# A change to a kernel

A Trainium2 kernel in Tile for eight cores. Each change is traced through the code before it is run; then its result is given, and at the end why.

## The inputs

From the reference program:

~~~python
kernel_name = 'mk_conv_preact_d1_conv_nhwc128_6d1b78'
_drawn_inputs = setup_float32
def setup_float32(seed: int = 0):
    np.random.seed(seed)
    _w = jnp.asarray
    def _rec_inputs():
        import jax
        import jax.numpy as jnp
        _gk = jax.random.key(0)
        x = -0.000125 + 0.9999 * jax.random.normal(jax.random.fold_in(_gk, 1), (16, 64, 256, 128), jnp.float32)
        return x
    x = _rec_inputs()
    def _L0_conv_setup():
        import jax, jax.numpy as jnp
        import numpy as np
        NUM_HEAD = 2
        key = jax.random.key(0)
        k1, k2, k3 = jax.random.split(key, 3)
        B, G, L, C = (16, 64, 256, 128)
        x = jax.random.normal(k1, (B, G, L, C), dtype=jnp.float32)
        W_qkv = jax.random.normal(k2, (3 * C, C), dtype=jnp.float32) * C ** (-0.5)
        b_qkv = jax.random.normal(k3, (3 * C,), dtype=jnp.float32) * 0.02
        return {'x': x, 'W_qkv': W_qkv, 'b_qkv': b_qkv}
    _L0_conv_all = _L0_conv_setup()
    _L0_conv_in = {k: v for k, v in _L0_conv_all.items() if k in ('W_qkv', 'b_qkv', )}
    del _L0_conv_all
    return {
        "x": x,
        "L0_conv_W_qkv": _L0_conv_in["W_qkv"],
        "L0_conv_b_qkv": _L0_conv_in["b_qkv"],
    }
def setup_float32(seed=0):
    import zlib
    import numpy as np
    out = dict(_drawn_inputs(seed))
    spreads = {}
    factors = {}
    for name, (base, spread) in spreads.items():
        noise = np.random.default_rng([zlib.crc32(name.encode()), seed]).standard_normal(out[name].shape)
        drawn = base * np.exp(spread * noise) if base else spread * noise
        out[name] = jnp.asarray(drawn.astype(out[name].dtype))
    for name, factor in factors.items():
        out[name] = (out[name] * factor).astype(out[name].dtype)
    return out
def setup_inputs():
    return {k: jnp.asarray(v).astype(jnp.bfloat16) for k, v in setup_float32(0).items()}
~~~

## The kernel

This version passes the check below.

~~~python
import concourse.bass as bass
import concourse.tile as tile
from concourse import mybir
from concourse.libnrt import PhysicalAddress, get_dma_mask_from_physical, logical_to_physical_core_id
from concourse.masks import make_identity
F32 = mybir.dt.float32
BF = mybir.dt.bfloat16
ALU = mybir.AluOpType
ACTF = mybir.ActivationFunctionType
AX = mybir.AxisListType
NC = 8
G8 = [list(range(NC))]
NBATCH = 16
GPC = 8
S = 6
V_BUFS = 3
N_UNITS = NBATCH * GPC // 2
rounds = [(0, 1), (1, 2)] + [(u, u + 2) for u in range(2, N_UNITS - 2, 2)] + [(62, 63), (63, 64)]
round_of = {u: r for r, (lo, hi) in enumerate(rounds) for u in range(lo, hi)}
STAT_GROUPS = [[0], [1, 2], [3]] + [[b, b + 1] for b in range(4, NBATCH, 2)]
def input_shard_spec():
    return {}
def kernel(tc, ins, outs):
    nc = tc.nc
    x, W, bqkv = ins["x"], ins["L0_conv_W_qkv"], ins["L0_conv_b_qkv"]
    out = outs[0]
    B, G, L, C = x.shape
    scale = float(C) ** -0.5
    xv = x.rearrange("b g (p j) c -> b p g (j c)", j=2)
    ov = out.rearrange("b g (p j) c -> b p g (j c)", j=2)
    import contextlib
    with contextlib.ExitStack() as st:
        const = st.enter_context(tc.sbuf_pool(name="const", bufs=1))
        work = st.enter_context(tc.sbuf_pool(name="work", bufs=3))
        spool = st.enter_context(tc.sbuf_pool(name="spool", bufs=1))
        small = st.enter_context(tc.sbuf_pool(name="small", bufs=2))
        ps_s = st.enter_context(tc.psum_pool(name="ps_s", bufs=2))
        ps_o = st.enter_context(tc.psum_pool(name="ps_o", bufs=1))
        ps_a = st.enter_context(tc.psum_pool(name="ps_a", bufs=2))
        w_sb = const.tile([128, 3, 128], BF, name="w_sb")
        nc.scalar.dma_start(out=w_sb[:], in_=W.rearrange("(t d) c -> d t c", t=3))
        b_sb = const.tile([3, 128], BF, name="b_sb")
        nc.scalar.dma_start(out=b_sb[:], in_=bqkv.rearrange("(t d) -> t d", t=3))
        bv_row = const.tile([1, 128], BF, name="bv_row")
        nc.scalar.dma_start(out=bv_row[:], in_=bqkv[256:384].rearrange("(o d) -> o d", o=1))
        pid = nc.sync.snap(nc.sync.partition_id())
        g0 = nc.sync.snap(pid * GPC)
        xs = [const.tile([128, GPC, 256], BF, name=f"x{b}") for b in range(NBATCH)]
        for h in range(4):
            nc.sync.dma_start(out=xs[0][:, 2 * h:2 * h + 2, :], in_=xv[0][:, bass.ds(g0 + 2 * h, 2), :])
        is0 = nc.sync.snap(pid == 0)
        def load(b):
            nc.sync.dma_start(out=xs[b][:], in_=xv[b][:, bass.ds(g0, GPC), :])
        load(1)
        load(2)
        def gated_load(b):
            nc.vector.memset(xs[b][0:1, 0, 0:2], 0.0)
            load(b)
        warm = const.tile([128, 512], BF, name="warm")
        nc.vector.memset(warm[:], 0.0)
        ident = const.tile([128, 128], BF, name="ident")
        make_identity(nc, ident[:])
        identf = const.tile([128, 128], F32, name="identf")
        nc.vector.tensor_copy(identf[:], ident[:])
        blk = const.tile([128, 128], F32, name="blk")
        nc.vector.reduce_sum(
            blk[:, 0:32], ident[:].rearrange("p (g e) -> p g e", e=4), axis=AX.X)
        blk2 = const.tile([128, 32, 4], F32, name="blk2")
        nc.vector.tensor_copy(blk2[:], blk[:, 0:32].unsqueeze(2).to_broadcast([128, 32, 4]))
        n_el = float(4 * G * L)
        sel = const.tile([2 * NC, 2], F32, name="sel")
        nc.vector.reduce_sum(sel[:], identf[0:2 * NC, 0:2 * NC].rearrange("p (r t) -> p t r", t=2), axis=AX.X)
        nc.vector.tensor_scalar(sel[:], sel[:], 1.0 / n_el, None, op0=ALU.mult)
        diag = const.tile([128, 64], F32, name="diag")
        nc.vector.tensor_tensor(diag[:], identf[:, 0:64], identf[:, 64:128], op=ALU.add)
        ones_c = const.tile([128, 1], BF, name="ones_c")
        nc.vector.memset(ones_c[:], 1.0)
        ones_r = const.tile([1, 128], BF, name="ones_r")
        nc.vector.memset(ones_r[:], 1.0)
        mhalf = const.tile([128, 16], F32, name="mhalf")
        nc.gpsimd.memset(mhalf[:], -0.5)
        vbufs = []
        for i in range(V_BUFS):
            v = const.tile([128, 4, 2, 65], BF, name=f"v{i}")
            nc.gpsimd.memset(v[:, :, :, 64:65], 1.0)
            vbufs.append(v)
        wT = const.tile([128, 3, 128], BF, name="wT")
        bT = const.tile([128, 3], F32, name="bT")
        bv = const.tile([128, 128], F32, name="bv")
        def prepare_weights():
            pw = ps_a.tile([128, 1024], BF, name="pa", tag="pa")
            for t in range(3):
                nc.tensor.transpose(pw[:, t * 128:(t + 1) * 128], w_sb[:, t, :], ident[:])
            nc.vector.tensor_copy(wT[:].rearrange("p t d -> p (t d)"), pw[:, 0:384])
            pb = ps_a.tile([128, 1024], BF, name="pa", tag="pa")
            nc.tensor.transpose(pb[:, 0:3], b_sb[:], ident[0:3, 0:3])
            nc.vector.tensor_copy(bT[:], pb[:, 0:3])
            pbv = ps_a.tile([128, 512], F32, name="pa", tag="pa")
            nc.tensor.matmul(pbv[:, 0:128], lhsT=ones_r[:], rhs=bv_row[:], start=True, stop=True)
            nc.vector.tensor_copy(bv[:], pbv[:, 0:128])
        mv = const.tile([128, NBATCH, 2], F32, name="mv")
        acc = ps_o.tile([128, 2, 512], F32, name="acc")
        xt = acc[:].rearrange("p n f -> p (n f)").bitcast(BF).rearrange("p (n f) -> p n f", n=2)[:, :, 768:1024]
        SG = {}
        group_of = {b: gi for gi, bs in enumerate(STAT_GROUPS) for b in bs}
        def gram_pe(b, h):
            n = GPC
            for k in range(n):
                kk = h * n + k
                ch = xs[b][:, kk // 2, (kk % 2) * 128:(kk % 2) * 128 + 128]
                for e in range(2):
                    half = ch[:, e * 64:e * 64 + 64]
                    nc.tensor.matmul(acc[e * 64:e * 64 + 64, h, 260:324], lhsT=half, rhs=half, start=(k == 0), stop=(k == n - 1), skip_group_check=True)
                for e in range(2):
                    half = ch[:, e * 64:e * 64 + 64]
                    nc.tensor.matmul(acc[e * 64:e * 64 + 64, h, 324:325], lhsT=half, rhs=ones_c[:], start=False, stop=(k == n - 1), skip_group_check=True)
        def gram_dve(b, h):
            sm = small.tile([128, 2], F32, name="sm", bufs=4)
            dg = small.tile([128, 64], F32, name="dg")
            nc.vector.tensor_tensor(dg[:], acc[:, h, 260:324], diag[:], op=ALU.mult)
            nc.vector.tensor_copy(sm[:, 0:1], acc[:, h, 324:325])
            nc.vector.reduce_sum(sm[:, 1:2], dg[:], axis=AX.X)
            SG["sm", b, h] = sm
        def group_pe(b):
            sms = [SG.pop(("sm", b, h)) for h in range(2)]
            pst = ps_a.tile([128, 512], F32, name="pa", tag="pa")
            for h in range(2):
                nc.tensor.matmul(pst[0:2, 0:128], lhsT=sms[h][:], rhs=blk2[:].rearrange("p g e -> p (g e)"), start=(h == 0), stop=(h == 1))
            SG["pst", b] = pst
        def group_dve(b):
            gi = group_of[b]
            bs = STAT_GROUPS[gi]
            nb, i = len(bs), bs.index(b)
            if i == 0:
                SG["mine", gi] = spool.tile([2, nb, 128], F32, name=f"mine{gi}", tag=f"mine{nb}")
                SG["every", gi] = spool.tile([2 * NC, nb, 128], F32, name=f"every{gi}", tag=f"every{nb}")
            nc.vector.tensor_copy(SG["mine", gi][:, i, :], SG.pop(("pst", b))[0:2, 0:128])
        def send_stats(gi):
            mine, every = SG["mine", gi], SG["every", gi]
            with tc.collective(replica_groups=G8, shared_outs=[every[:]], sems=1, stream="stat") as cc:
                inc = cc.remote_dma_broadcast_einops(
                    every[:].rearrange("p n f -> p (n f)"), mine[:].rearrange("p n f -> p (n f)"),
                    remote_sem=cc.sems[0], repeat="R p f -> S (R p) f")
                cc.wait_inc(cc.sems[0], inc, acquire=[every[:]])
        def stats_pe(gi):
            every, bs = SG["every", gi], STAT_GROUPS[gi]
            for i in range(len(bs)):
                nc.tensor.matmul(acc[:, 1, 330 + 2 * i:332 + 2 * i], lhsT=every[:, i, :], rhs=sel[:], start=True, stop=True)
        def stats_fin(gi):
            bs = STAT_GROUPS[gi]
            nb = len(bs)
            m = small.tile([128, nb, 2], F32, name="m", tag=f"m{nb}")
            nc.vector.tensor_copy(m[:].rearrange("p n t -> p (n t)"), acc[:, 1, 330:330 + 2 * nb])
            eng = nc.gpsimd
            var = small.tile([128, nb], F32, name="var", tag=f"var{nb}")
            eng.tensor_tensor(var[:], m[:, :, 0], m[:, :, 0], op=ALU.mult)
            eng.tensor_tensor(var[:], m[:, :, 1], var[:], op=ALU.subtract)
            eng.tensor_scalar(var[:], var[:], 0.0, 1e-5, op0=ALU.max, op1=ALU.add)
            eng.tensor_tensor(mv[:, bs[0]:bs[0] + nb, 1], var[:], mhalf[:, 0:nb], op=ALU.pow)
            eng.tensor_copy(mv[:, bs[0]:bs[0] + nb, 0], m[:, :, 0])
        def finish_stats(gi):
            stats_pe(gi)
            stats_fin(gi)
        rz_all = const.tile([128, N_UNITS, 8], F32, name="rz_all")
        T = {}
        def tr(u):
            if u >= N_UNITS:
                return
            b, p = u // 4, u % 4
            for i in range(4):
                nc.tensor.transpose(xt[:, i // 2, (i % 2) * 128:(i % 2) * 128 + 128], xs[b][:, 2 * p + i // 2, (i % 2) * 128:(i % 2) * 128 + 128], ident[:])
        def norm(u):
            if u >= N_UNITS:
                return
            b = u // 4
            xn = work.tile([128, 512], BF, name="xn")
            nc.vector.tensor_scalar(xn[:].rearrange("p (n f) -> p n f", n=2), xt, mv[:, b, 0:1], mv[:, b, 1:2], op0=ALU.subtract, op1=ALU.mult)
            T["xn", u] = xn
        def k_pe(u):
            if u >= N_UNITS:
                return
            pk = ps_a.tile([128, 512], F32, name="pa", tag="pa")
            nc.tensor.matmul(pk[:], lhsT=wT[:, 1, :], rhs=T["xn", u][:], start=True, stop=True)
            T["pk", u] = pk
        def q_pe(u):
            if u >= N_UNITS:
                return
            pq = ps_a.tile([128, 512], F32, name="pa", tag="pa")
            nc.tensor.matmul(pq[:], lhsT=wT[:, 0, :], rhs=T["xn", u][:], start=True, stop=True)
            T["pq", u] = pq
        def k_act(u):
            if u >= N_UNITS:
                return
            k = work.tile([128, 512], BF, name="k")
            nc.scalar.activation(k[:], T.pop(("pk", u))[:], ACTF.Identity, bias=bT[:, 1:2])
            T["k", u] = k
        def q_dve(u):
            if u >= N_UNITS:
                return
            q = work.tile([128, 512], BF, name="q")
            nc.vector.tensor_scalar(q[:], T.pop(("pq", u))[:], bT[:, 0:1], None, op0=ALU.add)
            T["q", u] = q
        def v_pe(u):
            if u >= N_UNITS:
                return
            xn = T.pop(("xn", u))
            pv = ps_a.tile([128, 512], F32, name="pa", tag="pa")
            for i in range(4):
                nc.tensor.matmul(pv[:, i * 128:(i + 1) * 128], lhsT=xn[:, i * 128:(i + 1) * 128], rhs=wT[:, 2, :], start=True, stop=True)
            T["pv", u] = pv
        def v_dve(u):
            if u >= N_UNITS:
                return
            v = vbufs[u % V_BUFS]
            nc.vector.tensor_tensor(
                v[:, :, :, 0:64], T.pop(("pv", u))[:].rearrange("p (i h c) -> p i h c", i=4, h=2),
                bv[:].rearrange("p (o h c) -> p o h c", o=1, h=2).to_broadcast([128, 4, 2, 64]), op=ALU.add)
        def score(u, n):
            if u >= N_UNITS:
                return
            q, k = T["q", u], T["k", u]
            s = ps_s.tile([128, 2, 2, 256], F32, name="s")
            for m in range(2):
                for h in range(2):
                    nc.tensor.matmul(
                        s[:, h, m, :], lhsT=k[h * 64:h * 64 + 64, n * 256 + m * 128:n * 256 + m * 128 + 128],
                        rhs=q[h * 64:h * 64 + 64, n * 256:n * 256 + 256], start=True, stop=True)
            T["s", u, n] = s
        def expo(u, n):
            if u >= N_UNITS:
                return
            p = work.tile([128, 2, 2, 256], BF, name="p", bufs=4)
            nc.scalar.activation(p[:], T.pop(("s", u, n))[:], ACTF.Exp, scale=scale)
            T["p", u, n] = p
        def attend(u, n):
            if not 0 <= u < N_UNITS:
                return
            p, v = T.pop(("p", u, n)), vbufs[u % V_BUFS]
            for j in range(2):
                for h in range(2):
                    g = j * 2 + h
                    for m in range(2):
                        nc.tensor.matmul(
                            acc[:, n, g * 65:g * 65 + 65], lhsT=p[:, h, m, j * 128:j * 128 + 128],
                            rhs=v[:, n * 2 + m, h, :], start=(m == 0), stop=(m == 1))
        ov4 = acc[:, :, 0:260].rearrange("p n (g e) -> p n g e", e=65)
        def rz_of(u):
            return rz_all[:, u, :].rearrange("p (n g o) -> p n g o", n=2, o=1)
        def recip(u):
            if 0 <= u < N_UNITS:
                nc.vector.reciprocal(rz_of(u), ov4[:, :, :, 64:65])
        def divide(u):
            if 0 <= u < N_UNITS:
                t = work.tile([128, 2, 4, 64], F32, name="t", bufs=4)
                nc.vector.tensor_tensor(t[:], ov4[:, :, :, 0:64], rz_of(u).to_broadcast([128, 2, 4, 64]), op=ALU.mult)
                T["t", u] = t
        def residual(u):
            if not 0 <= u < N_UNITS:
                return
            b, pr = u // 4, u % 4
            r = round_of[u]
            lo = rounds[r][0]
            if u == lo:
                T["ot", r] = work.tile([128, 1024], BF, name="ot", bufs=4)
            if u == N_UNITS - 1:
                check_range(len(CHUNKS) - 1)
                nc.vector.memset(T["ot", r][:, 513:514], 1.0)
                nc.vector.tensor_reduce(T["ot", r][:, 512:513], okc[:], axis=AX.X, op=ALU.min)
            o_t = T["ot", r]
            nc.gpsimd.tensor_tensor(
                o_t[:, (u - lo) * 512:(u - lo + 1) * 512], T.pop(("t", u))[:].rearrange("p n g c -> p (n g c)"),
                xs[b][:, 2 * pr:2 * pr + 2, :].rearrange("p n f -> p (n f)"), op=ALU.add)
            if u == rounds[r][1] - 1:
                send_round(r, T["ot", r])
        recv = [[const.tile([128, 1024], BF, name=f"recv{s}_{k}") for k in range(NC - 1)] for s in range(S)]
        last_recv = recv[(len(rounds) - 1) % S]
        for t in last_recv:
            nc.gpsimd.memset(t[:, 512:514], 1.0)
        CHUNKS = [(0, 32), (32, 56), (56, 64)]
        okc = const.tile([128, len(CHUNKS)], F32, name="okc")
        def check_range(i):
            lo, hi = CHUNKS[i]
            z = rz_all[:, lo:hi, :].rearrange("p u e -> p (u e)")
            n = (hi - lo) * 8
            ge = small.tile([128, 256], F32, name="ge", bufs=1)
            nc.vector.tensor_scalar(ge[:, 0:n], z, 1e-25, None, op0=ALU.is_ge)
            nc.vector.scalar_tensor_tensor(ge[:, 0:n], z, 1e25, ge[:, 0:n], op0=ALU.is_le, op1=ALU.mult)
            nc.vector.tensor_reduce(okc[:, i:i + 1], ge[:, 0:n], axis=AX.X, op=ALU.min)
        piggy = {}
        def send_round(r, o_t):
            lo, hi = rounds[r]
            gi = piggy.get(r)
            stat = [SG["every", gi][:]] if gi is not None else []
            b, p0, w = lo // 4, lo % 4, (hi - lo) * 512
            rs = recv[r % S]
            with tc.collective(replica_groups=G8, shared_outs=[t[:] for t in rs] + stat, sems=1 + len(stat), stream=f"d{r % 2}", alternate_barrier_sems=True) as cc:
                if stat:
                    mine, every = SG["mine", gi], SG["every", gi]
                    inc = cc.remote_dma_broadcast_einops(
                        every[:].rearrange("p n f -> p (n f)"), mine[:].rearrange("p n f -> p (n f)"),
                        remote_sem=cc.sems[1], repeat="R p f -> S (R p) f")
                    cc.wait_inc(cc.sems[1], inc, acquire=stat)
                for arm in tc.SwitchCoreId([mybir.EngineType.Pool], n=128):
                    rank = arm.logical % NC
                    if rank == 0:
                        cc.wait_entry_barrier(synchronizes=[t[:] for t in rs])
                        n = 0
                        for lg in range(1, NC):
                            src = logical_to_physical_core_id(arm.logical + lg, 0, trn_type="TRN2")
                            n += bin(get_dma_mask_from_physical(src, arm.pa.phys)).count("1")
                        cc.wait_inc(cc.sems[0], n, acquire=[t[:] for t in rs])
                    else:
                        root = logical_to_physical_core_id(arm.logical - rank, 0, trn_type="TRN2")
                        mask = get_dma_mask_from_physical(arm.pa.phys, root)
                        sw = w + (2 if r == len(rounds) - 1 else 0)
                        cc.remote_dma(rs[rank - 1][:, 0:sw], o_t[:, 0:sw], remote_sem=cc.sems[0],
                                      pid=PhysicalAddress.from_phys(root).pnc, routing_id=arm.pa.rid, dma_engine_mask=mask)
            ng = 2 * (hi - lo)
            step = min(ng, 4)
            for k in range(NC):
                src = (o_t if k == 0 else rs[k - 1])[:, 0:w].rearrange("p (n f) -> p n f", f=256)
                gs = k * GPC + 2 * p0
                for i in range(0, ng, step):
                    nc.sync.dma_start(out=ov[b][:, gs + i:gs + i + step, :], in_=src[:, i:i + step, :], cond=is0)
        ET = mybir.EngineType
        pe_todo, dve_todo, end_todo = {}, {}, {}
        def at(todo, u, f, *args):
            todo.setdefault(u, []).append(lambda: f(*args))
        def plan(gi, halves, at_unit, fin):
            (r,) = [i for i, (lo, hi) in enumerate(rounds) if hi == at_unit]
            piggy[r] = gi
            for b, (h0, h1) in zip(STAT_GROUPS[gi], halves):
                for h, u in enumerate((h0, h1)):
                    at(pe_todo, u, gram_pe, b, h)
                    at(dve_todo, u + 1, gram_dve, b, h)
                at(end_todo, h1 + 2, group_pe, b)
                at(end_todo, h1 + 2, group_dve, b)
            at(end_todo, fin, stats_pe, gi)
            at(end_todo, fin, stats_fin, gi)
        plan(2, [(0, 1)], 4, 7)
        plan(3, [(2, 3), (4, 5)], 8, 11)
        plan(4, [(6, 7), (9, 11)], 14, 18)
        plan(5, [(14, 16), (18, 20)], 24, 27)
        plan(6, [(22, 24), (26, 28)], 32, 35)
        plan(7, [(30, 32), (34, 36)], 40, 43)
        plan(8, [(38, 40), (42, 44)], 48, 51)
        at(dve_todo, 53, check_range, 0)
        at(dve_todo, 58, check_range, 1)
        loads = {u: u + 11 for u in range(NBATCH - 11)}
        def warm_up(n):
            wp = ps_s.tile([128, 2, 2, 256], F32, name="s")
            for _ in range(n):
                nc.tensor.matmul(wp[:, 0, :, :].rearrange("p m l -> p (m l)"), lhsT=warm[:, 0:128], rhs=warm[:], start=True, stop=True)
        with tc.manual_schedule(engines={ET.PE, ET.Activation, ET.DVE, ET.Pool}):
            warm_up(10)
            gram_pe(0, 0)
            gram_pe(0, 1)
            warm_up(2)
            gram_dve(0, 0)
            gram_dve(0, 1)
            group_pe(0)
            group_dve(0)
            send_stats(0)
            for b in range(3, 7):
                gated_load(b)
            prepare_weights()
            tr(0)
            gram_pe(1, 0)
            gram_pe(1, 1)
            gram_dve(1, 0)
            gram_dve(1, 1)
            warm_up(2)
            group_pe(1)
            group_dve(1)
            gram_pe(2, 0)
            gram_pe(2, 1)
            gram_dve(2, 0)
            gram_dve(2, 1)
            warm_up(2)
            group_pe(2)
            group_dve(2)
            warm_up(2)
            finish_stats(0)
            send_stats(1)
            warm_up(4)
            norm(0)
            for b in range(7, 11):
                gated_load(b)
            k_pe(0)
            q_pe(0)
            k_act(0)
            tr(1)
            q_dve(0)
            norm(1)
            score(0, 0)
            v_pe(0)
            tr(2)
            v_dve(0)
            k_pe(1)
            q_pe(1)
            k_act(1)
            norm(2)
            q_dve(1)
            tr(3)
            for u in range(N_UNITS + 1):
                if u == 1:
                    finish_stats(1)
                if u in loads:
                    gated_load(loads[u])
                attend(u - 1, 1)
                k_pe(u + 2)
                score(u, 1)
                q_pe(u + 2)
                expo(u, 0)
                recip(u - 1)
                norm(u + 3)
                divide(u - 1)
                for f in dve_todo.get(u, ()):
                    f()
                residual(u - 1)
                k_act(u + 2)
                q_dve(u + 2)
                score(u + 1, 0)
                v_pe(u + 1)
                tr(u + 4)
                v_dve(u + 1)
                attend(u, 0)
                expo(u, 1)
                for todo in (pe_todo, end_todo):
                    for f in todo.get(u, ()):
                        f()
        fl = ps_a.tile([128, 512], F32, name="pa", tag="pa")
        flags = [T["ot", len(rounds) - 1]] + last_recv
        for i, t in enumerate(flags):
            nc.tensor.matmul(fl[0:1, 0:1], lhsT=t[:, 512:513], rhs=ones_c[:], start=(i == 0), stop=(i == NC - 1))
        bad = const.tile([1, 1], mybir.dt.int32, name="bad")
        nc.vector.tensor_scalar(bad[:], fl[0:1, 0:1], 128.0 * NC - 0.5, None, op0=ALU.is_lt)
        bad_reg = nc.values_load(bad[0:1, 0:1], min_val=0, max_val=1)
        with tc.If(bad_reg != 0):
            with tc.For_i(0, B, 1) as ib:
                mvb = small.tile([128, 1, 2], F32, name="mvb", bufs=1)
                nc.vector.tensor_copy(mvb[:], mv[:, bass.ds(ib, 1), :])
                with tc.For_i(0, G, 1) as ig:
                    safe_row(nc, work, small, ps_s, ps_a, xv, ov, ib, ig, mvb, ident, wT, bT, bv, scale)
def safe_row(nc, work, small, ps_s, ps_a, xv, ov, ib, ig, mvb, ident, wT, bT, bv, scale):
    xf = work.tile([128, 1, 1, 256], BF, name="sx", tag="k")
    nc.sync.dma_start(out=xf[:], in_=xv.rearrange("b p g f -> p b g f")[:, bass.ds(ib, 1), bass.ds(ig, 1), :])
    x = xf[:].rearrange("p b g f -> p (b g f)")
    px = ps_a.tile([128, 1024], BF, name="pa", tag="pa")
    for j in range(2):
        nc.tensor.transpose(px[:, j * 128:j * 128 + 128], x[:, j * 128:j * 128 + 128], ident[:])
    xn = work.tile([128, 256], BF, name="sxn", tag="xn")
    nc.vector.tensor_scalar(xn[:], px[:, 0:256], mvb[:, 0, 0:1], mvb[:, 0, 1:2], op0=ALU.subtract, op1=ALU.mult)
    qk = work.tile([128, 2, 256], BF, name="sqk", tag="q")
    pq = ps_a.tile([128, 512], F32, name="pa", tag="pa")
    for t in range(2):
        nc.tensor.matmul(pq[:, t * 256:t * 256 + 256], lhsT=wT[:, t, :], rhs=xn[:], start=True, stop=True)
        nc.vector.tensor_scalar(qk[:, t, :], pq[:, t * 256:t * 256 + 256], bT[:, t:t + 1], None, op0=ALU.add)
    v = work.tile([128, 2, 128], BF, name="sv", tag="ot", bufs=4)
    pv = ps_a.tile([128, 512], F32, name="pa", tag="pa")
    for j in range(2):
        nc.tensor.matmul(pv[:, j * 128:j * 128 + 128], lhsT=xn[:, j * 128:j * 128 + 128], rhs=wT[:, 2, :], start=True, stop=True)
        nc.vector.tensor_tensor(v[:, j, :], pv[:, j * 128:j * 128 + 128], bv[:], op=ALU.add)
    s = ps_s.tile([128, 4, 256], F32, name="s")
    for j in range(2):
        for h in range(2):
            hs = slice(h * 64, h * 64 + 64)
            nc.tensor.matmul(s[:, j * 2 + h, :], lhsT=qk[hs, 0, j * 128:j * 128 + 128], rhs=qk[hs, 1, :], start=True, stop=True)
    top = small.tile([128, 4], F32, name="stop", bufs=1)
    nc.vector.reduce_max(top[:], s[:], axis=AX.X)
    nc.vector.tensor_scalar(top[:], top[:], -scale, None, op0=ALU.mult)
    p = work.tile([128, 4, 256], BF, name="sp", tag="p", bufs=4)
    for e in range(4):
        nc.scalar.activation(p[:, e, :], s[:, e, :], ACTF.Exp, scale=scale, bias=top[:, e:e + 1])
    z = small.tile([128, 4], F32, name="sz", bufs=1)
    nc.vector.reduce_sum(z[:], p[:], axis=AX.X)
    nc.vector.reciprocal(z[:], z[:])
    pT = work.tile([128, 8, 128], BF, name="spT", tag="p", bufs=4)
    pp = ps_a.tile([128, 1024], BF, name="pa", tag="pa")
    for e in range(4):
        for m in range(2):
            nc.tensor.transpose(pp[:, (e * 2 + m) * 128:(e * 2 + m + 1) * 128], p[:, e, m * 128:m * 128 + 128], ident[:])
    nc.vector.tensor_copy(pT[:].rearrange("p e f -> p (e f)"), pp[:])
    po = ps_a.tile([128, 512], F32, name="pa", tag="pa")
    for e in range(4):
        for m in range(2):
            nc.tensor.matmul(po[:, e * 64:e * 64 + 64], lhsT=pT[:, e * 2 + m, :], rhs=v[:, m, (e % 2) * 64:(e % 2) * 64 + 64], start=(m == 0), stop=(m == 1))
    t = work.tile([128, 4, 64], F32, name="st", tag="t", bufs=4)
    nc.vector.tensor_tensor(t[:], po[:, 0:256].rearrange("p (e c) -> p e c", e=4), z[:].unsqueeze(2).to_broadcast([128, 4, 64]), op=ALU.mult)
    o = work.tile([128, 1, 1, 256], BF, name="so", tag="k")
    nc.vector.tensor_tensor(o[:].rearrange("p b g f -> p (b g f)"), t[:].rearrange("p e c -> p (e c)"), x, op=ALU.add)
    nc.sync.dma_start(out=ov.rearrange("b p g f -> p b g f")[:, bass.ds(ib, 1), bass.ds(ig, 1), :], in_=o[:])
~~~

## The check

Each version is built for the chip and then run in the instruction-level simulator with its race detector on. The run must end, and the outputs must be finite and agree with the reference within bounds. A version can fail by a data race, a semaphore race, a deadlock, NaN or inf, wrong values, a read of memory that it has not written, or a refusal by the build. The simulator fills memory that was never written with NaN and refuses most reads of bytes that still belong to an earlier tile. Tile gives a tile its slot at its first write; tiles of one tag take their slots in the order in which the code first writes them, while other ready work may be reordered; a deadlock over slots is found when the kernel is built.

## Change 1, to the kernel above

~~~diff
--- before.py
+++ after.py
@@ -316,6 +316,7 @@
                         cc.remote_dma(rs[rank - 1][:, 0:sw], o_t[:, 0:sw], remote_sem=cc.sems[0],
                                       pid=PhysicalAddress.from_phys(root).pnc, routing_id=arm.pa.rid, dma_engine_mask=mask)
             ng = 2 * (hi - lo)
+            if b == 15: return
             step = min(ng, 4)
             for k in range(NC):
                 src = (o_t if k == 0 else rs[k - 1])[:, 0:w].rearrange("p (n f) -> p n f", f=256)
@@ -434,10 +435,10 @@
         for i, t in enumerate(flags):
             nc.tensor.matmul(fl[0:1, 0:1], lhsT=t[:, 512:513], rhs=ones_c[:], start=(i == 0), stop=(i == NC - 1))
         bad = const.tile([1, 1], mybir.dt.int32, name="bad")
-        nc.vector.tensor_scalar(bad[:], fl[0:1, 0:1], 128.0 * NC - 0.5, None, op0=ALU.is_lt)
+        nc.vector.tensor_scalar(bad[:], fl[0:1, 0:1], 128.0 * NC - 0.5, None, op0=ALU.is_gt)
         bad_reg = nc.values_load(bad[0:1, 0:1], min_val=0, max_val=1)
         with tc.If(bad_reg != 0):
-            with tc.For_i(0, B, 1) as ib:
+            with tc.For_i(15, B, 1) as ib:
                 mvb = small.tile([128, 1, 2], F32, name="mvb", bufs=1)
                 nc.vector.tensor_copy(mvb[:], mv[:, bass.ds(ib, 1), :])
                 with tc.For_i(0, G, 1) as ig:
~~~

### Trace

1. Hunks.
 - `if b == 15: return` in `send_round`: touches the output DMAs of rounds with `lo // 4 == 15`, and the reads of `o_t` and `rs`.
 - `is_lt` becomes `is_gt`: touches `bad`, `bad_reg` and the `tc.If`.
 - `tc.For_i(15, B, 1)`: touches `ib`, the `mv` index, and the `xv` and `ov` batch index.

2. Which rounds return early? `rounds` has 2 + 30 + 2 = 34 entries. Round 0 is (0,1), a middle one such as (30,32) has b=7, and the last three are (60,62), (62,63), (63,64). Only these three, rounds 31 to 33, have b=15. The return stands after the `with tc.collective` block, so the barrier, `wait_inc` and `remote_dma` are still traced. Semaphore counts stay unchanged.

3. Do the removed readers leave a buffer unordered? Rounds 31, 32 and 33 use `recv` slots 1, 2 and 3, and no later round writes them. Slot 3 is `last_recv`; its columns 512:513 are read by the flag matmul after `wait_inc(cc.sems[0], n, acquire=...)`. Slots 1 and 2 simply have no reader in their last use. This closes.

4. What does the flag become? On core 0 the eight flags are 1.0 each over 128 partitions: the sum is 1024 against 1023.5, so `is_gt` gives 1. Other cores have `nc.gpsimd.memset(t[:, 512:514], 1.0)` for seven flags plus their own, again 1024. With a healthy run `bad_reg` is 1 on every core, so the branch that was skipped before now executes.

5. Is batch 15 covered? `ib` takes only 15 and `ig` runs 0, ..., 31, ..., 63. The removed writes covered `gs = k*8 + 2*p0` plus steps over units 60..63, which is all 64 groups. No location is written by both paths. `mv[:, 15, :]` comes from group 8, [14, 15], finished at unit 51. The unguarded store on non-root cores lands in their own `out`, as the remote gather to the root implies.

6. Are `safe_row`'s values right? `px` holds channels by tokens, and `xn` uses mean and rstd per channel. `qk[:, 0]` is q and `qk[:, 1]` is k. `s[:, j*2+h]` is queries of block j by 256 keys. `top` is the negative scaled maximum, so exp is at most 1. `pT[:, e*2+m]` is keys by queries, and head `e % 2` picks v columns. The `po` groups finish one after another, so a later start clears bits but keeps data. The final `(e c)` order equals j*128 + h*64 + c. No algebra fault and no unwritten read appears.

7. Do slots or engines fail? `ps_a` gives five tiles per row over 2 slots, each consumed before its slot returns. "k" holds `xf` and `o` in 3 slots; "p" holds two tiles in 4. VectorE SBUF pairs all start at partition 0. The loop back edge is a barrier. This closes.

8. Do the score matmuls of `safe_row` share a bank unsafely? The writes are `nc.tensor.matmul(s[:, j * 2 + h, :], lhsT=qk[hs, 0, ...], rhs=qk[hs, 1, :])`. With h=0 the operands lie on partitions 0..63, with h=1 on 64..127: K=64 at row tiles 0 and 64. Each output is 256 fp32, 1 KiB. For j=0, h=0 takes bytes 0..1023 and h=1 bytes 1024..2047, both in the tile's first 2 KiB bank and all four quadrants. For j=1 the pair shares the second bank.

9. Does queue order protect them? The Trainium skill's PSUM page says TensorE writes from different row tiles of one tiling mode into one bank × quadrant raise a collision, and that software must synchronise them. Tile gives two TensorE instructions queue order only, which does not suffice across row tiles. Nothing but program order stands between h=0 and h=1. The main path differs: `s[:, h, m, :]` puts h=0 in one bank and h=1 in the next, so its alternating row tiles never share a bank. Other short-K matmuls, such as `stats_pe` with K=16 at partition 0, overlap the rows of a full-K neighbour and are not disjoint row tiles.

10. Weighing. Arithmetic, coverage, slots and semaphores close. The remaining fault is the row-tile pair in one bank, met in the first fallback row on every core and formerly hidden by the untaken branch. The forecast is a PSUM bank conflict; the doubt is whether the detector models two TensorE row tiles. Otherwise the values should agree.

Verdict before the run: it fails with a data race (chance of passing: 39 in 100).

### Result

The version failed with a data race.

~~~text
concourse.bass_interp.WorkerRaceCondition: Worker process crashed during simulation: 2 (exit code 1), 3 (exit code 1), 4 (exit code 1), 5 (exit code 1), 6 (exit code 1), 7 (exit code 1), 8 (exit code 1)
Worker 2 raised bass_rust.PsumBankConflict: PSUM bank conflict (core 1): PE WRITE(s_10501) and the earlier PE WRITE(s_10501) both use PSUM bank 0, partitions 0-31, and nothing orders them: the earlier instruction is PE instruction #6532 and engine PE is only synchronized with PE instructions through #6528. PSUM collision: two Tensor Engine matmuls from different row tiles (stationary operands at SBUF partitions 0 and 64, tiling mode 64x128) write the same PSUM bank quadrant (partitions 0-127 and 0-127) without ordering. The PE array runs different row tiles of one tiling mode concurrently; on  [cut]
Prior Instruction I-10502 :  PE Matmult wait:S[DVE_88]>=483 out=[dt.float32@s_10501_set:[[1024, 128], [1, 256]]] in=[dt.bfloat16@sqk_10489_set+256:[[512, 64], [1, 256]], dt.bfloat16@sqk_10489_set:[[512, 64], [1, 128]]] start_tensor_calc=True stop_tensor_calc=True tile_size=(64, 128) tile_position=(0, 0) ldweights=False  layer=timed_kernel
Current Instruction I-10503 :  PE Matmult out=[dt.float32@s_10501_set+256:[[1024, 128], [1, 256]]] in=[dt.bfloat16@sqk_10489_set+33024:[[512, 64], [1, 256]], dt.bfloat16@sqk_10489_set+32768:[[512, 64], [1, 128]]] start_tensor_calc=True stop_tensor_calc=True tile_size=(64, 128) tile_position=(64, 0) ldweights=False  layer=timed_kernel
Prior Instruction Traceback:
File "kernel.py", line 445, in kernel
safe_row(nc, work, small, ps_s, ps_a, xv, ov, ib, ig, mvb, ident, wT, bT, bv, scale)
File "kernel.py", line 469, in safe_row
nc.tensor.matmul(s[:, j * 2 + h, :], lhsT=qk[hs, 0, j * 128:j * 128 + 128], rhs=qk[hs, 1, :], start=True, stop=True)
F
~~~

## Trying a fix

Steps 8 and 9 found it: I-10502 and I-10503 are `safe_row`'s h=0 and h=1 score matmuls for j=0, stationary at partitions 0 and 64, both in PSUM bank 0 of `s_10501`. A repair must give each head its own bank; this one keeps `p` in its old order.

~~~diff
--- before.py
+++ after.py
@@ -467,5 +467,5 @@
         for h in range(2):
             hs = slice(h * 64, h * 64 + 64)
-            nc.tensor.matmul(s[:, j * 2 + h, :], lhsT=qk[hs, 0, j * 128:j * 128 + 128], rhs=qk[hs, 1, :], start=True, stop=True)
+            nc.tensor.matmul(s[:, h * 2 + j, :], lhsT=qk[hs, 0, j * 128:j * 128 + 128], rhs=qk[hs, 1, :], start=True, stop=True)
     top = small.tile([128, 4], F32, name="stop", bufs=1)
     nc.vector.reduce_max(top[:], s[:], axis=AX.X)
@@ -473,5 +473,6 @@
     p = work.tile([128, 4, 256], BF, name="sp", tag="p", bufs=4)
     for e in range(4):
-        nc.scalar.activation(p[:, e, :], s[:, e, :], ACTF.Exp, scale=scale, bias=top[:, e:e + 1])
+        f = (e % 2) * 2 + e // 2
+        nc.scalar.activation(p[:, e, :], s[:, f, :], ACTF.Exp, scale=scale, bias=top[:, f:f + 1])
     z = small.tile([128, 4], F32, name="sz", bufs=1)
     nc.vector.reduce_sum(z[:], p[:], axis=AX.X)
~~~

Head 0 now writes only the first 2 KiB bank of `s` and head 1 only the second, so no bank receives both row tiles. `top` follows the order of `s`, and the index `f` restores the order j, h in `p`, so every later line keeps its meaning. No space or count changes. The risk is a fault hidden further on: the rest of the fallback, its store to `out`, or core 0, whose worker the message does not list. Chance of passing: 80 in 100.

The patched version passed the check.

The run confirms that giving each head its own bank clears the conflict and that `f` keeps the outputs within bounds; the patched version was not run on a chip. The patch cures the fault: it adds no wait, keeps all of change 1 and gives up no overlap between the two row tiles. The two hunks passed together, and neither was run alone. The risks named in the forecast did not show. That a repair "must give each head its own bank" was too strict: a wait that orders one row tile's write after the other's would also meet the rule.

## Why change 1 failed

The rule, from the message and the Trainium skill's PSUM page, is that different row tiles of one tiling mode may not write one bank and quadrant unordered, and queue order does not count. Before the change `bad_reg` stayed 0, so the branch never ran. By that page a run on the chip would go wrong too: error 1004 for such writes of 4 or more fp32 columns.

The trace in hindsight. The forecast was right. Step 8 decided it, with step 4 showing that the branch now runs and step 9 supplying the rule. Step 10's doubt, "whether the detector models two TensorE row tiles", is settled: it does. The patched version reorders only `s` and `top`; from `p` on, the order that step 6 works through was run and passed.

To carry over. When a change inverts a guard so that a fallback runs for the first time, check the fallback's matmuls with K below 128: those of one tiling mode whose operands start at different row tiles must not write the same PSUM bank and quadrant unless a wait or an explicit drain orders them; separate banks are one way to meet this.
